# A change to a kernel

A Trainium2 kernel in raw Bass. Each change is traced through the code before it is run; then its result is given, and at the end why.

## The inputs

From the reference program:

~~~python
kernel_name = 'mk_gnn_ffn_d2_gnn_r8_4d6b20'
~~~

The reference program's inputs, by name, type and shape:

~~~text
x: float32 [1250, 512]
src: int32 [21250]
dst: int32 [21250]
L0_gnn_W: float32 [512, 512]
L0_gnn_b: float32 [512]
L0_gnn_gamma: float32 [512]
L0_gnn_beta: float32 [512]
L0_ffn_Wq: float32 [512, 1024]
L0_ffn_bq: float32 [1024]
L0_ffn_keys: float32 [8, 2, 256, 64]
L0_ffn_w_down: float32 [65536, 512]
L0_ffn_w_up: float32 [65536, 512]
L1_gnn_W: float32 [512, 512]
L1_gnn_b: float32 [512]
L1_ffn_W: float32 [8, 512, 512]
~~~

## The kernel

This version passes the check below. Parts that the changes do not touch are left out, as marked.

~~~python
from contextlib import ExitStack
import numpy as np
import concourse.bass as bass
from concourse import mybir
F32 = mybir.dt.float32
F16 = mybir.dt.float16
I32 = mybir.dt.int32
I16 = mybir.dt.int16
U32 = mybir.dt.uint32
ALU = mybir.AluOpType
ACT = mybir.ActivationFunctionType
AX = mybir.AxisListType
P = 128
N = 1250
D = 512
E = 21250
NT = -(-N // P)
NPAD = NT * P
LAST = N - (NT - 1) * P
FT = D // P
H = 8
NK = 256
HK = H * 8
EPS = 1e-5
BPS = 4
# ... lines 26 to 30 left out
CHUNKS = [(0, 512), (512, 512), (1024, N - 1024)]
CODE_CHUNKS = [(0, 512), (512, 512), (1024, NPAD - 1024)]
GS = 2
NG = HK // GS
# ... lines 35 to 44 left out
UNITS = [(f, c0, n) for c0, n in CHUNKS for f in range(FT)]
NU = len(UNITS)
class Places:
    def __init__(self, y_stats, y_inv, y_norm, y_copy, y_keep, queries, q_lag, scores, s_lag, m_lag, sums):
        self.y_stats, self.y_root, self.y_inv, self.y_norm, self.y_flip = y_stats, y_stats, y_inv, y_norm, y_norm
        self.y_copy, self.y_keep = y_copy, y_keep
        self.queries, self.q_copy = queries, [q + q_lag for q in queries]
        self.scores = scores
# ... lines 53 to 55 left out
        self.sums, self.best, self.place, self.codes = sums, sums + 1, sums + 2, sums + 3
        self.match, self.rows, self.index, self.exps, self.softmax = sums + 4, sums + 5, sums + 6, sums + 5, sums + 11
STEADY = Places(-36, -32, -32, -28, 2, [8 * c - 28 for c in range(4)], 4, [4 * h - 24 for h in range(H)], 4, 3, 13)
FIRST = Places(-6, -4, -3, -1, 1, [0, 2, 6, 8], 1, [2 * h + 2 for h in range(H)], 1, 1, 19)
# ... lines 60 to 65 left out
TWO_BANKS = (PAIRED - 1) * NU + 6
UNIT_MM, UNIT_ADD, WIDEN = {}, {}, {}
for p_ in range(PAIRED + 1):
    step_, add_ = (5, 6) if p_ < PAIRED - 1 else (3, 4) if p_ < PAIRED else (1, 3)
    for u_ in range(NU):
        m_ = (2 * p_ + 2) * NG + 17 + step_ * u_ if p_ < PAIRED else (NT - 1) * NG + 20 + u_
        UNIT_MM[m_], UNIT_ADD[m_ + add_] = p_ * NU + u_, p_ * NU + u_
        if u_ % FT == 0:
            WIDEN[m_ - min(step_, 3)] = 3 * p_ + u_ // FT
class Net:
    pass
def lay_out(nc, ctx, k):
    def sb(name, cols, dt=F32, rows=P):
        return ctx.enter_context(nc.sbuf_tensor(name, [rows, cols], dt))
# ... lines 80 to 83 left out
    k.outT = sb("outT", FT * NPAD)
# ... lines 85 to 87 left out
    k.qT = sb("qT", H // 2 * P)
    k.gt = sb("gt", D)
    k.h1bc = sb("h1bc", 2 * D)
    k.sca = sb("sca", 2 * NK)
    k.diag = sb("diag", DB * GS * P)
# ... lines 93 to 101 left out
    k.em = k.outT[0:NS, 0:2 * SPAN].bitcast(I32)
    k.emf = k.outT[0:NS, 2 * SPAN:4 * SPAN]
# ... lines 104 to 109 left out
    k.ohs = k.outT[:, :].bitcast(F16)
    k.ohb = k.diag[:, :].bitcast(F16)
    k.far = k.gt[:, :].bitcast(F16)
    k.dsum = k.yT[:, 0:2 * P]
    k.dg = k.outT[:, 0:NT * P]
    k.wq = k.qk[:, 0:4096]
# ... lines 116 to 122 stand in the diff
    k.upper = k.y[:, 0:P]
    k.ones1 = k.y[:, P:2 * P]
    k.xb = [k.x[:, r * NPAD:r * NPAD + ROW] for r in range(XR)]
    k.zT = [k.yT, k.gt]
    k.ident = sb("ident", P)
    k.eps = sb("eps", 1)
    k.thr = sb("thr", NT)
    k.thri = sb("thri", NT, I32)
    k.qcol = sb("qcol", 2, rows=NS)
    k.qcoli = sb("qcoli", 1, I32, rows=NS)
    k.lt = sb("lt", 2 * NT, rows=NT)
    k.iota8 = sb("iota8", 8)
    k.iota8h = sb("iota8h", 8, F16)
    k.iota8i = sb("iota8i", 8, I32)
    k.bins = sb("bins", BINS - 1)
    k.par = sb("par", 4 * FT + H)
    k.mm = sb("mm", 2, rows=NS)
    k.ov = k.big[0:NS, 2304:2304 + 4 * NT]
    k.lh = sb("lh", 4, rows=NT)
    k.row = sb("row", 3 * NT, rows=1)
    k.bnd = sb("bnd", 3 * NT, I32, rows=1)
# ... lines 144 to 147 left out
    k.degin = sb("degin", NT)
    k.deg = sb("deg", 3 * NT)
    k.dsq = sb("dsq", 3 * NT)
    k.dri = sb("dri", 3 * NT)
    k.comb = sb("comb", NT)
    k.bst = sb("bst", FT * 3 * 6)
# ... lines 154 to 159 stand in the diff
    k.hco = sb("hco", 2)
    k.yco = sb("yco", 4)
    k.top = sb("top", 2 * HK)
    k.topi = sb("topi", 2 * HK, U32)
    k.topf = sb("topf", 2 * HK, F16)
    k.best = sb("best", HK)
    k.pos = sb("pos", HK, U32)
    k.posab = sb("posab", 2 * HK, U32)
    k.posf = sb("posf", 2 * HK, F16)
    k.iab = sb("iab", 2 * HK)
    k.pick = sb("pick", 2 * H * 64)
    k.all = k.pick[:, 0:H * 64]
    k.sc = [k.sca[:, :], k.pick[:, H * 64:2 * H * 64]]
    k.pickh = k.pick[:, 0:H * 64].bitcast(F16)
    k.idx = [sb(f"idx{b}", HK, I32) for b in range(2)]
    k.sm = sb("sm", HK)
    k.ex = k.sm
    k.ssum = sb("ssum", 2 * H)
    k.prob = sb("prob", 2 * HK)
    k.inner = sb("inner", HK)
    def piece(at, n):
        return k.pick[:, at:at + n]
    k.gtb = piece(0, NT * (BINS - 1))
    k.mem = piece(80, NT)
    k.sel = piece(96, NT * BINS)
    k.rank = piece(176, NT * BINS)
    k.cnt = piece(256, (NT + 1) * BINS)
    k.cmp = piece(344, BINS * NT)
    k.tiles = piece(424, BINS)
    k.base = piece(432, BINS)
    k.lt8 = piece(440, BINS * BINS)
    k.posn = piece(504, NT)
    k.binf = piece(520, SLOTS)
    k.cmps = piece(544, SLOTS * BINS)
    k.iotas = piece(704, SLOTS)
    k.iotasi = piece(724, SLOTS).bitcast(I32)
    k.bini = piece(744, SLOTS).bitcast(I32)
    k.posi = piece(764, NT).bitcast(I32)
    k.ids = piece(774, NT).bitcast(I32)
    k.oid = [piece(784 + r, 1).bitcast(I32) for r in range(XR)]
    k.used = piece(790, 1)
    k.less = piece(791, 1)
    k.begun = piece(792, ROUNDS)
    k.fullf = piece(802, 1)
    k.rounds = piece(804, 2).bitcast(I32)
    k.last_full = piece(806, 1).bitcast(I32)
    def ps(name, cols, dt=F32):
        return ctx.enter_context(nc.psum_tensor(name, [P, cols], dt))
    k.acc = [ps(f"acc{s}", 3 * 512) for s in range(2)]
    k.tr = [ps(f"tr{s}", 512) for s in range(2)]
    banks = [k.acc[s][:, b * 512:(b + 1) * 512] for s in range(2) for b in range(3)]
    k.TK = [k.tr[0][:, :], k.tr[1][:, :]]
    k.YT = banks[1]
    k.G = [banks[0], banks[1]]
    k.ZB = banks[0:2]
    k.RK = banks[4:6]
    k.Q = banks[1]
    k.S = k.acc[1][:, 0:1024].rearrange("p (c n) -> p c n", c=2)
    k.slot = [k.big[:, s * 1024:(s + 1) * 1024] for s in range(16)]
    k.slot += [k.AT[:, NT * NPAD // 2 + s * 1024:NT * NPAD // 2 + (s + 1) * 1024] for s in range(RING * GS - 16)]
    k.few = k.AT[:, 0:NT * NPAD // 2].bitcast(I16)
# ... lines 221 to 226 stand in the diff
        k.nc = nc
        lay_out(nc, ctx, k)
        def sem(name):
            return ctx.enter_context(nc.semaphore(name))
        k.consts = sem("consts")
        k.stage_zero = sem("stage_zero")
# ... lines 233 to 237 left out
        k.par_in = sem("par_in")
# ... lines 239 to 268 left out
        k.dinvB_ready = sem("dinvB_ready")
        k.agg_ready = sem("agg_ready")
        k.aggT_done = sem("aggT_done")
        k.out_ready = sem("out_ready")
        k.outT_done = sem("outT_done")
        k.bnvar_ready = sem("bnvar_ready")
# ... lines 275 to 280 stand in the diff
        k.y_kept = sem("y_kept")
        k.sc_ready = sem("sc_ready")
        k.unlooped = sem("unlooped")
        k.few_ready = sem("few_ready")
        k.wide_ready = sem("wide_ready")
        k.g_ready = sem("g_ready")
        k.g_used = sem("g_used")
        k.tk_ready = sem("tk_ready")
        k.x1_done = sem("x1_done")
# ... lines 290 to 297 left out
        k.qT_done = sem("qT_done")
        k.s_ready = sem("s_ready")
        k.topk_done = sem("topk_done")
        k.idx_ready = sem("idx_ready")
        k.exp_in = sem("exp_in")
# ... lines 303 to 349 left out
def sync_program(sp, k):
# ... lines 351 to 360 left out
    sp.dma_start(k.x[0:LAST, (NT - 1) * D:NT * D], k.x_d[(NT - 1) * P:N, :]).then_inc(k.x_in, 16)
    sp.wait_ge(k.stage_zero, 1)
    zeros = k.zs_d.rearrange("(p t) c -> p (t c)", p=P)
    for c0 in range(0, SLOTS * ROW, 2 * NPAD):
        n = min(2 * NPAD, SLOTS * ROW - c0)
        sp.dma_start(zeros[:, c0:c0 + n], k.stage[:, 0:n]).then_inc(k.cleared, 16)
    sp.dma_start(k.w0.rearrange("p (f n) -> p f n", n=D),
                 k.w0t_d.rearrange("(f p) n -> p f n", p=P)).then_inc(k.w_in, 16)
    sp.dma_start(k.par[:, :], k.par_d).then_inc(k.par_in, 16)
    sp.dma_start(k.wq.rearrange("p (f n) -> p f n", n=H * P),
                 k.wq_d.rearrange("(f p) n -> p f n", p=P)).then_inc(k.wq_in, 16)
    sp.dma_start(k.keys, k.keys_d).then_inc(k.keys_in, 16)
    sp.wait_ge(k.grp_done, NT * NG + RING)
    sp.wait_ge(k.x2_done, NT)
    sp.dma_start(k.b1, k.b1_d.partition_broadcast(P)).then_inc(k.b1_in, 16)
    for f in range(FT):
# ... lines 377 to 395 left out
    for r in range(XR):
        sp.wait_ge(k.stored[r], landed[0 if r < XR // 2 else 1])
        sp.sem_inc(k.finished, 1)
def pool_program(pool, k):
    pool.memset(k.ei, NO_NODE).then_inc(k.edges_pre, 1)
    pool.memset(k.x[:, (NT - 1) * D:NT * D], 0.0).then_inc(k.xpad, 1)
    pool.memset(k.ident[:, :], 0.0)
# ... lines 403 to 405 left out
    pool.memset(k.eps[:, :], EPS)
# ... lines 407 to 411 left out
    pool.affine_select(out=k.ident[:, :], in_=k.ident[:, :], compare_op=ALU.not_equal, fill=1.0, base=0,
# ... lines 413 to 419 left out
    pool.tensor_copy(k.iota8h[:, :], k.iota8i[:, :])
    pool.drain()
    pool.tensor_scalar(k.qcol[:, 0:1], k.qcoli[:, :], -FAR, None, ALU.add)
    pool.tensor_scalar(k.qcol[:, 1:2], k.qcoli[:, :], 1.0, None, ALU.add)
    pool.tensor_scalar(k.bins[:, :], k.iota8[:, 0:BINS - 1], 0.5, -1.5, ALU.mult, ALU.add)
# ... lines 425 to 432 stand in the diff
            if n == 8:
                pool.wait_ge(k.few_ready, 1)
            for s in range(GS):
                j = g * GS + s
                pool.indirect_dma_start(
                    out=k.slot[r * GS + s], out_offset=None, in_=k.wdu_d,
                    in_offset=bass.IndirectOffsetOnAxis(ap=k.idx[i % 2][:, j:j + 1], axis=0),
# ... lines 440 to 452 left out
    for t in range(NT):
        tile_ = k.x[:, t * D:(t + 1) * D]
        pool.tensor_tensor(tile_, tile_, k.b1, ALU.add).then_inc(k.xb_ready, 1)
    pool.wait_ge(k.g_ready, (PAIRED + 2) * NU)
    pool.tensor_scalar(k.zxv[:, :, 2 * D:ROW], k.ids.unsqueeze(2), -1.0, ID0, ALU.mult, ALU.add)
# ... lines 458 to 463 left out
    def store(m, r):
        pool.wait_ge(k.x4_done, m + 3)
        pool.sem_inc(k.x4_seen, 1)
        pool.indirect_dma_start(out=k.out_d, out_offset=bass.IndirectOffsetOnAxis(ap=k.oid[r], axis=0),
                                in_=k.xb[r][:, D:2 * D], in_offset=None, bounds_check=N - 1,
# ... lines 469 to 478 left out
def act_program(act, k):
    copy = ACT.Copy
    act.wait_ge(k.consts, 1)
    act.wait_ge(k.edgeT_ready, 1)
    for c, table in enumerate((k.key, k.neg)):
        ins = act.activation(table.rearrange("p (q b) -> p b q", b=BPS),
                             k.tr[c][:, 0:BPS * NS].rearrange("p (b q) -> p b q", b=BPS), copy)
    ins.then_inc(k.edgeT_done, 1)
    act.wait_ge(k.row_ready, 1)
    act.activation(k.row[:, :], k.tr[0][0:1, 0:3 * NT], copy).then_inc(k.lh_ready, 1)
    def near(t, n, shift):
        q = k.nc.s_assert_within(act.snap(n + shift), 0, NS - 1,
                                 skip_runtime_bounds_check_because="first <= n < end, so lo <= q < hi <= NS")
        half = act.snap((n & 1) * (BPS * P))
        quarter = act.snap((n & 3) * (BPS * P))
        act.wait_ge(k.oh_used, n * BPS + BPS)
        for b in range(BPS):
            act.activation(k.far[:, bass.ds(half + b * P, P)], k.iota[:, NPAD + t * P:NPAD + (t + 1) * P], ACT.Abs,
                           bias=k.neg[:, bass.ds(q * BPS + b, 1)])
        act.drain()
        act.activation(k.ohb[:, bass.ds(quarter, BPS * P)], k.far[:, bass.ds(half, BPS * P)], ACT.Relu, bias=k.ones[:, 0:1],
                       scale=-1.0).then_inc(k.ohb_ready, 1)
    def keep_counts(t):
        at = k.AT[:, :].rearrange("p (j c) -> p j c", c=NPAD)
        act.wait_ge(k.acc_ready, t + 1)
        act.activation(at[:, :, t * P:(t + 1) * P], k.acc[t % 2][:, 0:NPAD].rearrange("p (j c) -> p j c", c=P),
                       copy).then_inc(k.at_done, 1)
# ... lines 506 to 515 left out
    def degree_roots(t0, t1, n):
        act.wait_ge(k.degs_ready, n)
        act.activation(k.dsq[:, 0:2 * NT].rearrange("p (c t) -> p c t", c=2)[:, :, t0:t1],
                       k.deg[:, 0:2 * NT].rearrange("p (c t) -> p c t", c=2)[:, :, t0:t1],
                       ACT.Sqrt).then_inc(k.degsq_ready, 1)
    act.wait_ge(k.stats0, 1)
    act.activation(k.rs[:, 0:NT], k.mv[:, NT:2 * NT], ACT.Sqrt, bias=k.eps[:, :]).then_inc(k.sd0_ready, 1)
# ... lines 523 to 527 left out
    act.activation(k.dinvB[:, 0:512], k.tr[0][:, :], copy)
    act.activation(k.dinvB[:, 512:1024], k.tr[1][:, :], copy).then_inc(k.dinvB_ready, 1)
    act.wait_ge(k.dinvB_psum, 2)
    act.activation(k.dinvB[:, 1024:NPAD], k.tr[0][:, 0:NPAD - 1024], copy).then_inc(k.dinvB_ready, 1)
    act.wait_ge(k.dego_ready, 1)
    act.activation(k.dsq[:, 2 * NT:3 * NT], k.deg[:, 2 * NT:3 * NT], ACT.Sqrt).then_inc(k.degosq_ready, 1)
    for t in range(NT):
        act.wait_ge(k.unlooped, t + 1)
        act.activation(k.few[:, t * NPAD:(t + 1) * NPAD] if t else k.few0, k.AT[:, t * NPAD:(t + 1) * NPAD], copy)
# ... lines 537 to 556 stand in the diff
    def x_root(i):
        act.wait_ge(k.xvar_ready, i + 1)
        act.activation(k.tsd[:, 1:2], k.tmv[:, 3:4], ACT.Sqrt, bias=k.eps[:, :]).then_inc(k.xsd_ready, 1)
    def copy_yT(i):
        act.wait_ge(k.yt_ready, i + 1)
        act.activation(k.yT[:, :], k.YT, copy).then_inc(k.yT_done, 1)
    def y_norm(i):
        act.wait_ge(k.yco_ready, i + 1)
        act.activation(k.y[:, :], k.x[:, i * D:(i + 1) * D], ACT.Identity, bias=k.yco[:, i % 2 * 2 + 1:i % 2 * 2 + 2],
                       scale=k.yco[:, i % 2 * 2:i % 2 * 2 + 1]).then_inc(k.y_ready, 1)
# ... lines 567 to 572 stand in the diff
        act.wait_ge(k.q_ready, 4 * i + c + 1)
        if 2 * c + i * H >= 4:
            act.wait_ge(k.s_ready, i * H + 2 * c - 2)
        for h in (2 * c, 2 * c + 1):
            act.activation(k.qT[:, (h % 4) * P:(h % 4 + 1) * P], k.Q[:, (h % 4) * P:(h % 4 + 1) * P], ACT.Identity,
                           bias=k.par[:, 4 * FT + h:4 * FT + h + 1]).then_inc(k.qT_done, 1)
    def copy_scores(i, h):
        act.wait_ge(k.s_ready, i * H + h + 1)
        if i * H + h >= 2:
            act.wait_ge(k.topk_done, i * H + h - 1)
        act.activation(k.sc[h % 2].rearrange("p (c n) -> p c n", c=2), k.S[:, :, 0:NK], copy).then_inc(k.sc_ready, 1)
    def widen(q):
        c0, n = CHUNKS[q % 3]
        if q >= 2:
            act.wait_ge(k.g_ready, (q - 1) * FT)
        for s, j in enumerate(UNIT_TILES[q // 3]):
            at = (q % 2) * 1024 + s * 512
            ins = act.activation(k.wide[:, at:at + n], k.few[:, j * NPAD + c0:j * NPAD + c0 + n], copy)
        ins.then_inc(k.wide_ready, 1)
    def x_norm(i):
# ... lines 593 to 595 left out
        act.activation(k.h1[i % 3], k.x[:, i * D:(i + 1) * D], ACT.Identity, bias=k.hco[:, 1:2],
                       scale=k.hco[:, 0:1]).then_inc(k.ht_ready, 1)
    def exps(i):
        act.wait_ge(k.exp_in, i + 1)
        act.activation(k.ex[:, :], k.sm[:, :], ACT.Exp).then_inc(k.exp_done, 1)
    def search_step(i, at, g):
        if g == at.y_root:
            y_root(i)
        if g == at.y_norm:
            y_norm(i)
        if g == at.y_copy:
            copy_yT(i)
        if g == at.y_keep:
            keep_y(i)
        if g in at.q_copy:
            copy_q(i, at.q_copy.index(g))
        if g in at.s_copy:
            copy_scores(i, at.s_copy.index(g))
        if g == at.exps:
            exps(i)
    def tile(i):
        for g in range(NG):
# ... lines 618 to 621 left out
            for j, at, place in at_search(i, g):
                search_step(j, at, place)
            n = i * NG + g
            if n in WIDEN:
                widen(WIDEN[n])
            act.wait_ge(k.inner_ready, n + 1)
            act.wait_ge(k.grp_done, n + 1 - DB + RING)
            for s in range(GS):
                j = g * GS + s
                c = (n % DB) * GS + s
# ... lines 632 to 642 stand in the diff
        tile(i)
    x_root(NT - 1)
    x_norm(NT - 1)
    for q in range(3 * PAIRED + 3, 3 * PAIRED + 6):
        widen(q)
    with act.Fori(0, NT) as t:
        act.wait_ge(k.var4_ready, t + 1)
        act.activation(k.rs[:, bass.ds(t, 1)], k.mv[:, bass.ds(t + NT, 1)], ACT.Sqrt,
                       bias=k.eps[:, :]).then_inc(k.sd4_ready, 1)
    def copy_zT(m, par):
        act.wait_ge(k.zt_ready, m + 1)
        act.activation(k.zT[par][:, :], k.ZB[par], copy).then_inc(k.zT_done, 1)
# ... lines 655 to 663 left out
def dve_program(dve, k):
# ... lines 665 to 668 left out
    dve.tensor_scalar(k.em, k.ei, P - 1, None, ALU.bitwise_and)
    dve.drain()
    dve.tensor_reduce(k.mm[:, 0:1], k.ef[:, 0:SPAN], AX.X, ALU.min)
    dve.tensor_reduce(k.mm[:, 1:2], k.ef[:, 0:SPAN], AX.X, ALU.max)
# ... lines 673 to 678 left out
    dve.tensor_scalar(b, k.thr[0:NS, :], float(P), k.mm[:, 0:1], ALU.add, ALU.is_gt)
    dve.drain()
    dve.tensor_tensor(a, a, b, ALU.mult)
    dve.drain()
    dve.tensor_scalar(low, a, k.qcol[:, 0:1], FAR, ALU.mult, ALU.add)
    dve.tensor_scalar(high, a, k.qcol[:, 1:2], None, ALU.mult)
# ... lines 685 to 689 left out
    dve.scalar_tensor_tensor(key, es, -float(NPAD), ed, ALU.add, ALU.add)
    dve.drain()
    dve.tensor_tensor(neg, md, ed, ALU.subtract)
    dve.tensor_tensor(key, key, ms, ALU.subtract)
# ... lines 694 to 697 left out
    lo, hi, ln, pos = (k.lh[:, c:c + 1] for c in range(4))
# ... lines 699 to 720 left out
        ins = dve.bn_aggr(mv[:, t, :], k.st[:, 6 * t:6 * t + 6])
    ins.then_inc(k.stats0, 1)
    dve.wait_ge(k.edgeT_done, 1)
    def marks(t, n, shift):
        q = k.nc.s_assert_within(dve.snap(n + shift), 0, NS - 1,
                                 skip_runtime_bounds_check_because="first <= n < end, so lo <= q < hi <= NS")
        half = dve.snap((n & 1) * (BPS * NPAD))
        for c in range(BPS):
            if c % 2 == 0:
                dve.wait_ge(k.oh_used, n * BPS + c + 2 + 2 * BPS)
            dve.tensor_scalar(k.ohs[:, bass.ds(half + c * NPAD, NPAD)], k.iota[:, t * P:t * P + NPAD], k.key[:, bass.ds(q * BPS + c, 1)], None,
                              ALU.is_equal).then_inc(k.oh_ready, 1)
    def sum_counts(t):
# ... lines 734 to 736 left out
        dve.tensor_reduce(k.dsum[:, (t % 2) * P:(t % 2 + 1) * P],
                          k.AT[:, :].rearrange("p (j c) -> p c j", c=NPAD)[:, t * P:(t + 1) * P, :],
                          AX.X, ALU.add).then_inc(k.dsum_ready, 1)
# ... lines 740 to 750 left out
    def degrees(t0, t1):
        def both(table):
            return table[:, 0:2 * NT].rearrange("p (c t) -> p c t", c=2)[:, :, t0:t1]
        dve.wait_ge(k.indeg_ready, t1)
        dve.tensor_scalar(k.deg[:, t0:t1], k.tr[1][:, t0:t1], 1.0, None, ALU.add)
        dve.tensor_scalar(k.deg[:, NT + t0:NT + t1], k.tr[1][:, t0:t1], 1.0, None, ALU.max)
        dve.drain().then_inc(k.degs_ready, 1)
        if t0 == 0:
            dve.wait_ge(k.sd0_ready, 1)
            dve.reciprocal(k.rs[:, NT:2 * NT], k.rs[:, 0:NT])
        dve.wait_ge(k.degsq_ready, 1 if t0 == 0 else 2)
        dve.reciprocal(both(k.dri), both(k.dsq))
        dve.drain()
        dve.tensor_tensor(k.comb[:, t0:t1], k.rs[:, NT + t0:NT + t1], k.dri[:, t0:t1], ALU.mult)
        dve.drain()
    def scaled_rows(t):
        loops = k.AT[:, t * NPAD + t * P:t * NPAD + (t + 1) * P]
        dve.tensor_tensor(loops, loops, k.ident[:, :], ALU.add)
        dve.tensor_scalar(k.h0[:, t * D:(t + 1) * D], k.x[:, t * D:(t + 1) * D], k.mv[:, t:t + 1],
                          k.comb[:, t:t + 1], ALU.subtract, ALU.mult)
# ... lines 771 to 779 left out
    dve.tensor_scalar(k.pq[:, 0:NT], k.rs[:, NT:2 * NT], 1.0, None, ALU.add)
    dve.tensor_tensor(k.pq[:, NT:2 * NT], k.rs[:, NT:2 * NT], k.mv[:, 0:NT], ALU.mult)
    for t in range(NT):
        dve.tensor_scalar(k.dg[:, t * P:(t + 1) * P], k.ident[:, :], k.dri[:, t:t + 1], None, ALU.mult)
    dve.drain().then_inc(k.dg_ready, 1)
    dve.tensor_reduce(k.degin[:, :], k.AT[:, :].rearrange("p (j c) -> p j c", c=NPAD), AX.X, ALU.add)
    dve.drain()
    dve.tensor_scalar(k.deg[:, 2 * NT:3 * NT], k.degin[:, :], -1.0, 1.0, ALU.add, ALU.max)
    dve.drain().then_inc(k.dego_ready, 1)
    for t in range(NT):
        tile = k.x[:, t * D:(t + 1) * D]
        dve.tensor_scalar(tile, tile, k.pq[:, t:t + 1], k.pq[:, NT + t:NT + t + 1], ALU.mult, ALU.subtract)
# ... lines 792 to 828 stand in the diff
        dve.bn_stats(k.tst[:, 0:6], k.x[:, i * D:(i + 1) * D])
        dve.drain()
        dve.bn_aggr(k.tmv[:, 0:4:2], k.tst[:, 0:6]).then_inc(k.yvar_ready, 1)
    def y_inv(i):
        dve.wait_ge(k.ysd_ready, i + 1)
        inv = k.yco[:, i % 2 * 2:i % 2 * 2 + 1]
        dve.reciprocal(inv, k.tsd[:, 0:1])
        dve.drain()
        dve.scalar_tensor_tensor(k.yco[:, i % 2 * 2 + 1:i % 2 * 2 + 2], k.tmv[:, 0:1], -1.0, inv, ALU.mult,
                                 ALU.mult).then_inc(k.yco_ready, 1)
    def x_add(i):
        dve.wait_ge(k.grp_done, i * NG + NG + RING)
        tile = k.x[:, i * D:(i + 1) * D]
        dve.tensor_tensor(tile, tile, k.O[i % 2], ALU.add).then_inc(k.x2_done, 1)
    def x_stats(i):
# ... lines 844 to 846 left out
        dve.bn_aggr(k.tmv[:, 1:4:2], k.tst[:, 6:12]).then_inc(k.xvar_ready, 1)
    def x_inv(i):
        dve.wait_ge(k.xsd_ready, i + 1)
        dve.reciprocal(k.tsd[:, 3:4], k.tsd[:, 1:2])
        dve.drain()
        dve.tensor_tensor(k.hco[:, 0:1], k.tsd[:, 3:4], k.dri[:, i + 2 * NT:i + 2 * NT + 1], ALU.mult)
        dve.drain()
        dve.scalar_tensor_tensor(k.hco[:, 1:2], k.tmv[:, 1:2], -1.0, k.hco[:, 0:1], ALU.mult,
                                 ALU.mult).then_inc(k.hco_ready, 1)
    def add_unit(n):
        f, c0, cols = UNITS[n % NU]
        piece = k.agg1[:, f * NPAD + c0:f * NPAD + c0 + cols]
        bank = k.G[n % 2 if n >= TWO_BANKS else 0][:, 0:cols]
        dve.wait_ge(k.g_ready, n + 1)
        if n < NU:
            dve.tensor_copy(piece, bank).then_inc(k.g_used, 1)
        else:
            dve.tensor_tensor(piece, piece, bank, ALU.add).then_inc(k.g_used, 1)
    def maxes(i, h):
        dve.wait_ge(k.sc_ready, i * H + h + 1)
        for c in range(2):
            dve.max(k.top[:, c * HK + h * 8:c * HK + h * 8 + 8], k.sc[h % 2][:, c * NK:(c + 1) * NK])
    def finds(i, h):
        dve.drain()
        for c in range(2):
            ins = dve.max_index(k.topi[:, c * HK + h * 8:c * HK + h * 8 + 8],
                                k.top[:, c * HK + h * 8:c * HK + h * 8 + 8], k.sc[h % 2][:, c * NK:(c + 1) * NK])
        ins.then_inc(k.topk_done, 1)
    def sums():
        dve.drain()
        shape = [P, H, 8, 8]
        t1 = k.top[:, 0:HK].rearrange("p (h a) -> p h a", h=H).unsqueeze(3).to_broadcast(shape)
        t2 = k.top[:, HK:2 * HK].rearrange("p (h b) -> p h b", h=H).unsqueeze(2).to_broadcast(shape)
        dve.tensor_tensor(k.all.rearrange("p (h a b) -> p h a b", h=H, a=8), t1, t2, ALU.add)
        dve.tensor_copy(k.topf[:, :], k.topi[:, :])
    def best():
# ... lines 883 to 889 left out
    def codes():
        dve.drain()
        best = k.best[:, :].rearrange("p (h a) -> p h a", a=8)
        dve.tensor_tensor(k.sm[:, :].rearrange("p (h a) -> p h a", a=8), best,
                          best[:, :, 0:1].to_broadcast([P, H, 8]), ALU.subtract).then_inc(k.exp_in, 1)
# ... lines 895 to 903 left out
    def rows():
# ... lines 905 to 908 left out
    def index(i):
# ... lines 910 to 912 left out
        dve.scalar_tensor_tensor(k.idx[i % 2][:, :], k.iab[:, 0:HK], float(NK), k.iab[:, HK:2 * HK],
                                 ALU.mult, ALU.add).then_inc(k.idx_ready, 1)
    def softmax(i):
        dve.wait_ge(k.exp_done, i + 1)
        ex = k.ex[:, :].rearrange("p (h a) -> p h a", a=8)
        dve.tensor_reduce(k.ssum[:, 0:H], ex, AX.X, ALU.add)
        dve.drain()
        dve.reciprocal(k.ssum[:, H:2 * H], k.ssum[:, 0:H])
        dve.drain()
        dve.tensor_tensor(k.prob[:, (i % 2) * HK:(i % 2 + 1) * HK].rearrange("p (h a) -> p h a", a=8), ex,
                          k.ssum[:, H:2 * H].unsqueeze(2).to_broadcast([P, H, 8]), ALU.mult)
        dve.drain()
    def search_step(i, at, g):
        if g == at.y_stats:
            y_stats(i)
        if g == at.y_inv:
            y_inv(i)
        if g in at.maxes:
            maxes(i, at.maxes.index(g))
        if g in at.finds:
            finds(i, at.finds.index(g))
        if g == at.sums:
            sums()
        if g == at.best:
            best()
        if g == at.place:
            place()
        if g == at.codes:
            codes()
        if g == at.match:
            match()
        if g == at.rows:
            rows()
        if g == at.index:
            index(i)
        if g == at.softmax:
            softmax(i)
    def tile(i):
        for g in range(NG):
            n = i * NG + g
# ... lines 953 to 960 left out
            for j, at, place_ in at_search(i, g):
                search_step(j, at, place_)
# ... lines 963 to 966 left out
            for s in range(GS):
                j = g * GS + s
                row = k.slot[r * GS + s][:, 0:D]
                ins = dve.tensor_tensor_reduce(
                    out=row, in0=row, in1=k.Y[i % 2],
# ... lines 972 to 981 stand in the diff
    for i in range(NT):
        tile(i)
    for n in range(NT * NG, NT * NG + 4):
        if n in UNIT_ADD:
            add_unit(UNIT_ADD[n])
# ... lines 987 to 992 left out
    def normed_row(t):
        dve.wait_ge(k.sd4_ready, t + 1)
        dve.reciprocal(k.rs[:, NT + t:NT + t + 1], k.rs[:, t:t + 1])
        dve.drain()
        dve.tensor_scalar(k.zx[t][:, 0:D], k.zx[t][:, D:2 * D], k.mv[:, t:t + 1], k.rs[:, NT + t:NT + t + 1],
                          ALU.subtract, ALU.mult)
    for t in range(NT):
        dve.wait_ge(k.g1_ready, t + 1)
        dve.wait_ge(k.xb_ready, t + 1)
        dve.scalar_tensor_tensor(k.zx[t][:, D:2 * D], k.tr[t % 2][:, :], k.dri[:, NT + t:NT + t + 1],
                                 k.x[:, t * D:(t + 1) * D], ALU.mult, ALU.add).then_inc(k.x3_done, 1)
# ... lines 1004 to 1007 left out
        else:
            dve.wait_ge(k.e_consts, 1)
            dve.tensor_tensor(k.lt8.rearrange("p (a b) -> p a b", a=BINS),
                              k.iota8[:, :].unsqueeze(1).to_broadcast([P, BINS, BINS]),
                              k.iota8[:, :].unsqueeze(2).to_broadcast([P, BINS, BINS]), ALU.is_lt)
        dve.drain()
        dve.bn_aggr(mv[:, t, :], k.st[:, 6 * t:6 * t + 6]).then_inc(k.var4_ready, 1)
# ... lines 1015 to 1017 left out
    dve.tensor_tensor(gtb, k.bins[:, :].unsqueeze(1).to_broadcast([P, NT, BINS - 1]),
                      k.zxv[:, :, 0:1].to_broadcast([P, NT, BINS - 1]), ALU.is_lt)
    dve.drain()
    dve.tensor_reduce(k.mem, gtb, AX.X, ALU.add)
    dve.drain()
    sel = k.sel.rearrange("p (t b) -> p t b", t=NT)
    dve.tensor_tensor(sel, k.iota8[:, :].unsqueeze(1).to_broadcast([P, NT, BINS]),
                      k.mem.unsqueeze(2).to_broadcast([P, NT, BINS]), ALU.is_equal).then_inc(k.sel_ready, 1)
# ... lines 1026 to 1028 left out
    for t in range(NT):
        dve.tensor_tensor(k.cnt[:, (t + 1) * BINS:(t + 2) * BINS], k.cnt[:, t * BINS:(t + 1) * BINS],
                          k.RK[1][:, t * BINS:(t + 1) * BINS], ALU.add)
# ... lines 1032 to 1077 left out
    dve.sem_inc(k.x4_done, 2)
# ... lines 1079 to 1086 left out
def pe_program(pe, k):
    ident = k.ident[:, :]
# ... lines 1089 to 1091 left out
        ins = pe.transpose(k.acc[0][0:NT, c * NS:(c + 1) * NS], k.ov[:, (2 + c) * NT:(3 + c) * NT],
                           k.ident[0:NS, 0:NS])
# ... lines 1094 to 1103 left out
    pe.matmul(k.tr[0][0:1, NT:3 * NT], k.lh[:, 2:3], k.lt[:, :], start=True, stop=True).then_inc(k.row_ready, 1)
    pe.wait_ge(k.bounds_ready, 2)
    pe.sem_inc(k.oh_used, 4 * BPS)
# ... lines 1107 to 1110 left out
    def counts(t):
        acc = k.acc[t % 2]
# ... lines 1113 to 1116 left out
        def step(n_step, begin):
            half = pe.snap((n_step & 1) * (BPS * NPAD))
            quarter = pe.snap((n_step & 3) * (BPS * P))
            pe.wait_ge(k.ohb_ready, n_step + 1)
            for b in range(BPS):
                pe.wait_ge(k.oh_ready, n_step * BPS + b + 1)
                for c0, n in CODE_CHUNKS:
                    ins = pe.matmul(acc[:, c0:c0 + n], k.ohb[:, bass.ds(quarter + b * P, P)],
                                    k.ohs[:, bass.ds(half + b * NPAD + c0, n)],
# ... lines 1126 to 1132 left out
        for c0, n in CODE_CHUNKS:
            ins = pe.matmul(acc[:, c0:c0 + 1], k.zero[:, 0:P], k.zero[:, 0:1], start=False, stop=True)
# ... lines 1135 to 1139 left out
    def piece(f, s, t, c0, n):
        return pe.matmul(k.acc[s][:, c0:c0 + n], k.h0[:, t * D + f * P:t * D + (f + 1) * P],
                         k.AT[:, t * NPAD + c0:t * NPAD + c0 + n], start=(t == 0), stop=(t == NT - 1))
    pe.wait_ge(k.at_done, NT - 1)
    for t in range(NT - 1):
        pe.wait_ge(k.h0_ready, t + 1)
        for c0, n in CHUNKS[0:2]:
            piece(0, 0, t, c0, n)
# ... lines 1148 to 1150 left out
    for t in range(NT - 1):
        piece(0, 0, t, *CHUNKS[2])
    pe.wait_ge(k.h0_ready, NT)
    for c0, n in CHUNKS:
        ins = piece(0, 0, NT - 1, c0, n)
    ins.then_inc(k.agg_ready, 1)
    pe.wait_ge(k.dg_ready, 1)
    for t in range(8):
        ins = pe.matmul(k.tr[t // 4][:, (t % 4) * P:(t % 4 + 1) * P], k.ones, k.dg[:, t * P:(t + 1) * P],
# ... lines 1160 to 1162 left out
    for t in range(8, NT):
        ins = pe.matmul(k.tr[0][:, (t - 8) * P:(t - 7) * P], k.ones, k.dg[:, t * P:(t + 1) * P],
                        start=True, stop=True)
    ins.then_inc(k.dinvB_psum, 1)
    for f in range(1, FT):
        if f >= 2:
            pe.wait_ge(k.aggT_done, f - 1)
# ... lines 1170 to 1196 stand in the diff
            ins = pe.transpose(k.YT[:, f * P:(f + 1) * P], k.y[:, f * P:(f + 1) * P], ident)
        ins.then_inc(k.yt_ready, 1)
    def queries(i, c):
        pe.wait_ge(k.yT_done, i + 1)
        if c:
            pe.wait_ge(k.qT_done, i * H + 2 * c)
        for h in (2 * c, 2 * c + 1):
            for f in range(FT):
                ins = pe.matmul(k.Q[:, (h % 4) * P:(h % 4 + 1) * P],
                                k.wq[:, f * H * P + h * P:f * H * P + (h + 1) * P],
                                k.yT[:, f * P:(f + 1) * P], start=(f == 0), stop=(f == FT - 1))
        ins.then_inc(k.q_ready, 1)
    def scores(i, h):
        pe.wait_ge(k.qT_done, i * H + h + 1)
        if i * H + h:
            pe.wait_ge(k.sc_ready, i * H + h)
        for c in range(2):
            half = slice(64 * c, 64 * c + 64)
            ins = pe.matmul(k.S[:, c, 0:NK], k.qT[half, (h % 4) * P:(h % 4 + 1) * P],
                            k.keys[half, h * NK:(h + 1) * NK], start=True, stop=True)
        ins.then_inc(k.s_ready, 1)
    def unit(n):
        f, c0, cols = UNITS[n % NU]
# ... lines 1220 to 1223 left out
        q = n // FT
        pe.wait_ge(k.wide_ready, q + 1)
        for s, j in enumerate(tiles):
# ... lines 1227 to 1230 left out
    def search_step(i, at, g):
        if g == at.y_flip:
            flip_y(i)
        if g in at.queries:
            queries(i, at.queries.index(g))
        if g in at.scores:
            scores(i, at.scores.index(g))
    def tile(i):
        for g in range(NG):
            for j, at, place in at_search(i, g):
                search_step(j, at, place)
            n = i * NG + g
# ... lines 1243 to 1245 left out
            for s in range(GS):
                row = k.slot[(n % RING) * GS + s][:, D:2 * D]
                c = ((n % DB) * GS + s) * P
                ins = pe.matmul(k.O[i % 2], k.diag[:, c:c + P], row,
                                start=(g == 0 and s == 0), stop=(g == NG - 1 and s == GS - 1))
            ins.then_inc(k.grp_done, 1)
# ... lines 1252 to 1261 stand in the diff
    for i in range(NT):
        tile(i)
    for u in range(NU):
        unit((PAIRED + 1) * NU + u)
    pe.wait_ge(k.g_used, (PAIRED + 2) * NU)
    pe.wait_ge(k.x2_done, NT)
    pe.wait_ge(k.w1_in, 16 * FT)
    for t in range(NT):
        if t >= 2:
            pe.wait_ge(k.x3_done, t - 1)
        for f in range(FT):
            ins = pe.matmul(k.tr[t % 2][:, :], k.agg1[:, f * NPAD + t * P:f * NPAD + (t + 1) * P],
                            k.w1[f], start=(f == 0), stop=(f == FT - 1))
# ... lines 1275 to 1281 left out
    def flip_z(m, r, use):
        pe.wait_ge(k.loaded[r], use * 16 + 16)
        for f in range(FT):
            ins = pe.transpose(k.ZB[r % 2][:, f * P:(f + 1) * P], k.xb[r][:, f * P:(f + 1) * P], ident)
        ins.then_inc(k.zt_ready, 1)
    def expert(m, r):
# ... lines 1288 to 1290 left out
        for f in range(FT):
            ins = pe.matmul(k.tr[r % 2][:, :], k.zT[r % 2][:, f * P:(f + 1) * P],
                            k.big[:, bass.ds(b * (FT * D) + f * D, D)], start=(f == 0), stop=(f == FT - 1))
# ... lines 1294 to 1337 left out
~~~

## The check

Each version is built for the chip and then run in the instruction-level simulator with its race detector on. The run must end, and the outputs must be finite and agree with the reference within bounds. A version can fail by a data race, a semaphore race, a deadlock, NaN or inf, wrong values, a read of memory that it has not written, or a refusal by the build. The simulator fills memory that was never written with NaN and refuses most reads of bytes that still belong to an earlier tile.

## Change 1, to the kernel above

~~~diff
--- before.py
+++ after.py
@@ -116,7 +116,6 @@
     k.keys = k.qk[:, 4096:6144]
     k.h1 = [k.gt[:, :], k.h1bc[:, 0:D], k.h1bc[:, D:2 * D]]
     k.agg1 = k.outT
-    k.gtt = [k.gt, k.diag]
     k.w1 = [k.qT[:, 0:D], k.sca[:, 0:D], k.diag[:, 0:D], k.diag[:, D:2 * D]]
     k.zx = [k.AT[:, t * ROW:(t + 1) * ROW] for t in range(NT)]
     k.zxv = k.AT[:, 0:NT * ROW].rearrange("p (t c) -> p t c", c=ROW)
@@ -154,6 +153,7 @@
     k.bmv = sb("bmv", 2 * FT)
     k.bsd = sb("bsd", FT)
     k.bsc = sb("bsc", 2 * FT)
+    k.bnm = sb("bnm", FT)
     k.tst = sb("tst", 12)
     k.tmv = sb("tmv", 4)
     k.tsd = sb("tsd", 4)
@@ -221,6 +221,8 @@
     k.few0 = k.wide[:, 0:NPAD // 2].bitcast(I16)
     k.Y = [banks[2], banks[5]]
     k.O = [k.tr[0][:, :], k.tr[1][:, :]]
+    k.early = [k.tr[0][:, :], k.tr[1][:, :], banks[2], banks[0]]
+    k.S1 = [banks[0][:, 0:NK], banks[5][:, 0:NK]]
 def program(nc, x_d, src_d, dst_d, w0t_d, par_d, wq_d, keys_d, wdu_d, w1_d, b1_d, we_d, out_d):
     k = Net()
     with ExitStack() as ctx:
@@ -275,6 +277,7 @@
         k.bnsd_ready = sem("bnsd_ready")
         k.bn_ready = sem("bn_ready")
         k.gelu_done = sem("gelu_done")
+        k.at_free = sem("at_free")
         k.ht_ready = sem("ht_ready")
         k.hco_ready = sem("hco_ready")
         k.yco_ready = sem("yco_ready")
@@ -425,8 +428,11 @@
     pool.drain().then_inc(k.consts, 1)
     pool.memset(k.stage, 0.0).then_inc(k.stage_zero, 1)
     for i in range(NT):
-        pool.wait_ge(k.idx_ready, i + 1)
         for g in range(NG):
+            if g == 0:
+                pool.wait_ge(k.idx_ready, i + 2 if i else 1)
+            if i == 0 and g == NG // 2:
+                pool.wait_ge(k.idx_ready, 2)
             n = i * NG + g
             r = n % RING
             pool.wait_ge(k.grp_done, n + 1)
@@ -537,20 +543,26 @@
         act.drain()
     act.activation(k.few[:, 0:NPAD], k.few0, copy).then_inc(k.few_ready, 1)
     act.wait_ge(k.par_in, 16)
-    for o in range(FT):
-        act.wait_ge(k.out_ready, o + 1)
-        act.activation(k.outT[:, o * NPAD:o * NPAD + N], k.acc[o % 2][:, 0:N], ACT.Identity,
-                       bias=k.par[:, o:o + 1]).then_inc(k.outT_done, 1)
-    act.wait_ge(k.bnvar_ready, 1)
-    act.activation(k.bsd[:, :], k.bmv[:, FT:2 * FT], ACT.Sqrt, bias=k.eps[:, :]).then_inc(k.bnsd_ready, 1)
-    act.wait_ge(k.bn_ready, 1)
-    def gelu(i, par):
-        if i > 1:
-            act.wait_ge(k.tk_ready, i - 1)
-        for o in range(FT):
-            ins = act.activation(k.gtt[par][:, o * P:(o + 1) * P], k.outT[:, o * NPAD + i * P:o * NPAD + (i + 1) * P],
-                                 ACT.Gelu, bias=k.bsc[:, FT + o:FT + o + 1], scale=k.bsc[:, o:o + 1])
-        ins.then_inc(k.gelu_done, 1)
+    def out_row(o):
+        for c, (c0, n) in enumerate(CHUNKS):
+            act.wait_ge(k.out_ready, 3 * o + c + 1)
+            act.activation(k.outT[:, o * NPAD + c0:o * NPAD + c0 + n], k.acc[o % 2][:, c0:c0 + n], ACT.Identity,
+                           bias=k.par[:, o:o + 1]).then_inc(k.outT_done, 1)
+        act.wait_ge(k.bnvar_ready, o + 1)
+        act.activation(k.bsd[:, o:o + 1], k.bmv[:, FT + o:FT + o + 1], ACT.Sqrt,
+                       bias=k.eps[:, :]).then_inc(k.bnsd_ready, 1)
+        act.wait_ge(k.bn_ready, o + 1)
+    def gelu(o, i0, i1):
+        piece = k.outT[:, o * NPAD + i0 * P:o * NPAD + i1 * P]
+        act.activation(piece, piece, ACT.Gelu, bias=k.bsc[:, FT + o:FT + o + 1],
+                       scale=k.bsc[:, o:o + 1]).then_inc(k.gelu_done, 1)
+    for o in range(FT - 1):
+        out_row(o)
+        gelu(o, 0, NT)
+    out_row(FT - 1)
+    gelu(FT - 1, 0, 1)
+    gelu(FT - 1, 1, 4)
+    gelu(FT - 1, 4, NT)
     def y_root(i):
         act.wait_ge(k.yvar_ready, i + 1)
         act.activation(k.tsd[:, 0:1], k.tmv[:, 2:3], ACT.Sqrt, bias=k.eps[:, :]).then_inc(k.ysd_ready, 1)
@@ -567,6 +579,10 @@
     def keep_y(i):
         if i >= 2:
             act.wait_ge(k.inner_ready, (i - 1) * NG)
+        elif i:
+            act.wait_ge(k.topk_done, H)
+        else:
+            act.wait_ge(k.x1_done, 4)
         act.activation(k.Y[i % 2], k.x[:, i * D:(i + 1) * D], ACT.Identity, bias=k.yco[:, i % 2 * 2 + 1:i % 2 * 2 + 2],
                        scale=k.yco[:, i % 2 * 2:i % 2 * 2 + 1]).then_inc(k.y_kept, 1)
     def copy_q(i, c):
@@ -632,11 +648,19 @@
                 ins = act.activation(k.diag[:, c * P:(c + 1) * P], k.ident[:, :], ACT.Relu,
                                      scale=k.inner[:, j:j + 1])
             ins.then_inc(k.diag_ready, 1)
-    gelu(0, 0)
-    for g in range(FIRST.y_root, FIRST.exps + 1):
-        search_step(0, FIRST, g)
-    for i in range(1, NT):
-        gelu(i, i % 2)
+    def first_scores(h):
+        act.wait_ge(k.s_ready, h + 1)
+        if h >= 4:
+            act.wait_ge(k.topk_done, h - 3)
+        act.activation(k.sc[h // 2 % 2].rearrange("p (c n) -> p c n", c=2), k.S[:, :, 0:NK], copy).then_inc(k.sc_ready, 1)
+    y_root(0)
+    y_norm(0)
+    copy_yT(0)
+    for c in range(4):
+        copy_q(0, c)
+        first_scores(2 * c)
+    keep_y(0)
+    exps(0)
     for g in range(FIRST.y_root, 0):
         search_step(1, FIRST, g)
     for i in range(NT):
@@ -792,37 +816,44 @@
     dve.wait_ge(k.degosq_ready, 1)
     dve.reciprocal(k.dri[:, 2 * NT:3 * NT], k.dsq[:, 2 * NT:3 * NT])
     dve.wait_ge(k.dinvB_ready, 2)
-    for f in range(FT):
+    def scaled_sums(f):
         dve.wait_ge(k.agg_ready, f + 1)
         dve.tensor_tensor(k.aggT[:, f * NPAD:f * NPAD + N], k.acc[f % 2][:, 0:N], k.dinvB[:, 0:N],
                           ALU.mult).then_inc(k.aggT_done, 1)
-    for t in range(NT):
+    def unloop(t):
+        dve.wait_ge(k.at_free, t + 1)
         loops = k.AT[:, t * NPAD + t * P:t * NPAD + (t + 1) * P]
         dve.tensor_tensor(loops, loops, k.ident[:, :], ALU.subtract).then_inc(k.unlooped, 1)
+    for f in range(FT - 1):
+        scaled_sums(f)
+    for t in range(NT - 1):
+        unloop(t)
+    scaled_sums(FT - 1)
+    unloop(NT - 1)
     dve.memset(k.outT[:, :].rearrange("p (o c) -> p o c", c=NPAD)[:, :, N:NPAD], 0.0)
     bmv = k.bmv[:, :].rearrange("p (c o) -> p o c", c=2)
+    dve.wait_ge(k.par_in, 16)
     for o in range(FT):
-        dve.wait_ge(k.outT_done, o + 1)
         for c, (c0, n) in enumerate(CHUNKS):
+            dve.wait_ge(k.outT_done, 3 * o + c + 1)
             dve.bn_stats(k.bst[:, (o * 3 + c) * 6:(o * 3 + c + 1) * 6], k.outT[:, o * NPAD + c0:o * NPAD + c0 + n])
         dve.drain()
-        dve.bn_aggr(bmv[:, o, :], k.bst[:, o * 18:(o + 1) * 18])
-    dve.drain().then_inc(k.bnvar_ready, 1)
-    dve.wait_ge(k.bnsd_ready, 1)
-    dve.reciprocal(k.bsd[:, :], k.bsd[:, :])
-    dve.wait_ge(k.par_in, 16)
-    dve.drain()
-    dve.tensor_tensor(k.bsc[:, 0:FT], k.bsd[:, :], k.par[:, FT:2 * FT], ALU.mult)
-    dve.drain()
-    dve.tensor_tensor(k.bsc[:, FT:2 * FT], k.bsc[:, 0:FT], k.bmv[:, 0:FT], ALU.mult)
-    dve.drain()
-    dve.tensor_tensor(k.bsc[:, FT:2 * FT], k.par[:, 2 * FT:3 * FT], k.bsc[:, FT:2 * FT], ALU.subtract)
-    dve.drain().then_inc(k.bn_ready, 1)
-    def add_gelu(i, par):
+        dve.bn_aggr(bmv[:, o, :], k.bst[:, o * 18:(o + 1) * 18]).then_inc(k.bnvar_ready, 1)
+        dve.drain()
+        dve.tensor_scalar(k.bnm[:, o:o + 1], k.bmv[:, o:o + 1], -1.0, None, ALU.mult)
+        dve.wait_ge(k.bnsd_ready, o + 1)
+        dve.reciprocal(k.bsd[:, o:o + 1], k.bsd[:, o:o + 1])
+        dve.drain()
+        dve.tensor_tensor(k.bsc[:, o:o + 1], k.bsd[:, o:o + 1], k.par[:, FT + o:FT + o + 1], ALU.mult)
+        dve.drain()
+        dve.scalar_tensor_tensor(k.bsc[:, FT + o:FT + o + 1], k.bnm[:, o:o + 1], k.bsc[:, o:o + 1],
+                                 k.par[:, 2 * FT + o:2 * FT + o + 1], ALU.mult, ALU.add)
+        dve.drain().then_inc(k.bn_ready, 1)
+    def add_gelu(i):
         dve.wait_ge(k.tk_ready, i + 1)
         tile = k.x[:, i * D:(i + 1) * D]
-        dve.tensor_tensor(tile, tile, k.TK[par], ALU.add).then_inc(k.x1_done, 1)
-    add_gelu(0, 0)
+        dve.tensor_tensor(tile, tile, k.early[i] if i < 4 else k.TK[i % 2], ALU.add).then_inc(k.x1_done, 1)
+    add_gelu(0)
     dve.memset(k.tmv[:, :], 1.0)
     dve.drain()
     def y_stats(i):
@@ -972,10 +1003,81 @@
                     scale=k.prob[:, (i % 2) * HK + j:(i % 2) * HK + j + 1], scalar=0.0, op0=ALU.mult, op1=ALU.add,
                     accum_out=k.inner[:, j:j + 1])
             ins.then_inc(k.inner_ready, 1)
-    for g in range(FIRST.y_stats, FIRST.softmax + 1):
-        search_step(0, FIRST, g)
-    for i in range(1, NT):
-        add_gelu(i, i % 2)
+    def first_pair(h):
+        dve.wait_ge(k.sc_ready, h // 2 + 1)
+        both = k.sc[h // 2 % 2]
+        for c in range(2):
+            dve.max(k.top[:, c * HK + h * 8:c * HK + h * 8 + 8], both[:, c * NK:(c + 1) * NK])
+        dve.drain()
+        for c in range(2):
+            ins = dve.max_index(k.topi[:, c * HK + h * 8:c * HK + h * 8 + 8],
+                                k.top[:, c * HK + h * 8:c * HK + h * 8 + 8], both[:, c * NK:(c + 1) * NK])
+        ins.then_inc(k.topk_done, 1)
+        h = h + 1
+        dve.wait_ge(k.s_ready, h + 1)
+        for c in range(2):
+            dve.max(k.top[:, c * HK + h * 8:c * HK + h * 8 + 8], k.S1[c])
+        dve.drain()
+        for c in range(2):
+            ins = dve.max_index(k.topi[:, c * HK + h * 8:c * HK + h * 8 + 8],
+                                k.top[:, c * HK + h * 8:c * HK + h * 8 + 8], k.S1[c])
+        ins.then_inc(k.topk_done, 1)
+    def first_half(b):
+        hh = H // 2
+        at, n = b * hh * 8, hh * 8
+        heads = slice(at, at + n)
+        dve.drain()
+        shape = [P, hh, 8, 8]
+        every = k.all[:, b * hh * 64:(b + 1) * hh * 64]
+        t1 = k.top[:, at:at + n].rearrange("p (h a) -> p h a", h=hh).unsqueeze(3).to_broadcast(shape)
+        t2 = k.top[:, HK + at:HK + at + n].rearrange("p (h b) -> p h b", h=hh).unsqueeze(2).to_broadcast(shape)
+        dve.tensor_tensor(every.rearrange("p (h a b) -> p h a b", h=hh, a=8), t1, t2, ALU.add)
+        rows_of = k.topf[:, 2 * at:2 * (at + n)]
+        dve.tensor_copy(rows_of.rearrange("p (c j) -> p c j", c=2),
+                        k.topi[:, :].rearrange("p (c j) -> p c j", c=2)[:, :, heads])
+        dve.drain()
+        for h in range(b * hh, (b + 1) * hh):
+            dve.max(k.best[:, h * 8:h * 8 + 8], k.all[:, h * 64:(h + 1) * 64])
+        dve.drain()
+        for h in range(b * hh, (b + 1) * hh):
+            dve.max_index(k.pos[:, h * 8:h * 8 + 8], k.best[:, h * 8:h * 8 + 8], k.all[:, h * 64:(h + 1) * 64])
+        dve.drain()
+        places = slice(2 * at, 2 * (at + n))
+        dve.tensor_scalar(k.posab[:, 2 * at:2 * at + n], k.pos[:, heads], 3, None, ALU.logical_shift_right)
+        dve.tensor_scalar(k.posab[:, 2 * at + n:2 * (at + n)], k.pos[:, heads], 7, None, ALU.bitwise_and)
+        dve.drain()
+        dve.tensor_copy(k.posf[:, places], k.posab[:, places])
+        dve.drain()
+        marked = k.pickh[:, 8 * 2 * at:8 * 2 * (at + n)]
+        dve.tensor_tensor(marked.rearrange("p (j a) -> p j a", a=8),
+                          k.posf[:, places].unsqueeze(2).to_broadcast([P, 2 * n, 8]),
+                          k.iota8h[:, :].unsqueeze(1).to_broadcast([P, 2 * n, 8]), ALU.is_equal)
+        dve.drain()
+        marked4 = marked.rearrange("p (h j a) -> p h j a", h=2 * hh, a=8)
+        dve.tensor_tensor(marked4, marked4, rows_of.rearrange("p (h a) -> p h a", a=8).unsqueeze(2)
+                          .to_broadcast([P, 2 * hh, 8, 8]), ALU.mult)
+        dve.drain()
+        dve.tensor_reduce(k.iab[:, places], marked.rearrange("p (j a) -> p j a", a=8), AX.X, ALU.add)
+        dve.drain()
+        dve.scalar_tensor_tensor(k.idx[0][:, heads], k.iab[:, 2 * at:2 * at + n], float(NK),
+                                 k.iab[:, 2 * at + n:2 * (at + n)], ALU.mult, ALU.add).then_inc(k.idx_ready, 1)
+    y_stats(0)
+    y_inv(0)
+    for i in range(1, 4):
+        add_gelu(i)
+    first_pair(0)
+    first_pair(2)
+    first_half(0)
+    first_pair(4)
+    first_pair(6)
+    first_half(1)
+    sums_of = k.best[:, :].rearrange("p (h a) -> p h a", a=8)
+    dve.tensor_tensor(k.sm[:, :].rearrange("p (h a) -> p h a", a=8), sums_of,
+                      sums_of[:, :, 0:1].to_broadcast([P, H, 8]), ALU.subtract).then_inc(k.exp_in, 1)
+    dve.sem_inc(k.sc_ready, H // 2)
+    softmax(0)
+    for i in range(4, NT):
+        add_gelu(i)
     dve.drain()
     for g in range(FIRST.y_stats, 0):
         search_step(1, FIRST, g)
@@ -1170,27 +1272,35 @@
         for t in range(NT):
             for c0, n in CHUNKS:
                 ins = piece(f, f % 2, t, c0, n)
-        ins.then_inc(k.agg_ready, 1)
+            if f == FT - 1 and t < NT - 1:
+                ins.then_inc(k.at_free, 1)
+        if f < FT - 1:
+            ins.then_inc(k.agg_ready, 1)
+    ins.then_inc(k.agg_ready, 1)
+    pe.sem_inc(k.at_free, 1)
     pe.wait_ge(k.w_in, 16)
     for o in range(FT):
         pe.wait_ge(k.aggT_done, FT - 1 if o == 0 else FT)
         if o >= 2:
-            pe.wait_ge(k.outT_done, o - 1)
+            pe.wait_ge(k.outT_done, 3 * (o - 1))
         for f in range(FT):
             if f == FT - 1:
                 pe.wait_ge(k.aggT_done, FT)
             for c0, n in CHUNKS:
                 ins = pe.matmul(k.acc[o % 2][:, c0:c0 + n], k.w0[:, f * D + o * P:f * D + (o + 1) * P],
                                 k.aggT[:, f * NPAD + c0:f * NPAD + c0 + n], start=(f == 0), stop=(f == FT - 1))
-        ins.then_inc(k.out_ready, 1)
-    def flip_gelu(i, par):
-        pe.wait_ge(k.gelu_done, i + 1)
-        if i > 1:
-            pe.wait_ge(k.x1_done, i - 1)
-        for o in range(FT):
-            ins = pe.transpose(k.TK[par][:, o * P:(o + 1) * P], k.gtt[par][:, o * P:(o + 1) * P], ident)
-        ins.then_inc(k.tk_ready, 1)
-    flip_gelu(0, 0)
+                if f == FT - 1:
+                    ins.then_inc(k.out_ready, 1)
+    def flip_gelu(i, bank, rows):
+        for o in rows:
+            ins = pe.transpose(bank[:, o * P:(o + 1) * P], k.outT[:, o * NPAD + i * P:o * NPAD + (i + 1) * P], ident)
+        return ins
+    pe.wait_ge(k.gelu_done, FT - 1)
+    for i in range(4):
+        flip_gelu(i, k.early[i], range(FT - 1))
+    for i in range(4):
+        pe.wait_ge(k.gelu_done, FT + 1 if i else FT)
+        flip_gelu(i, k.early[i], range(FT - 1, FT)).then_inc(k.tk_ready, 1)
     def flip_y(i):
         pe.wait_ge(k.y_ready, i + 1)
         for f in range(FT):
@@ -1252,10 +1362,28 @@
     pe.wait_ge(k.wq_in, 16)
     pe.wait_ge(k.keys_in, 16)
     pe.sem_inc(k.grp_done, RING)
-    for g in range(FIRST.y_flip, FIRST.scores[-1] + 1):
-        search_step(0, FIRST, g)
-    for i in range(1, NT):
-        flip_gelu(i, i % 2)
+    def first_scores(h):
+        pe.wait_ge(k.qT_done, h + 1)
+        if h == 1:
+            pe.wait_ge(k.x1_done, 4)
+        elif h % 2:
+            pe.wait_ge(k.topk_done, h - 1)
+        elif h:
+            pe.wait_ge(k.sc_ready, h // 2)
+        for c in range(2):
+            half = slice(64 * c, 64 * c + 64)
+            ins = pe.matmul(k.S1[c] if h % 2 else k.S[:, c, 0:NK], k.qT[half, (h % 4) * P:(h % 4 + 1) * P],
+                            k.keys[half, h * NK:(h + 1) * NK], start=True, stop=True)
+        ins.then_inc(k.s_ready, 1)
+    flip_y(0)
+    for c in range(4):
+        queries(0, c)
+        first_scores(2 * c)
+        first_scores(2 * c + 1)
+    pe.wait_ge(k.gelu_done, FT + 2)
+    for i in range(4, NT):
+        pe.wait_ge(k.x1_done, max(i - 1, 4))
+        flip_gelu(i, k.TK[i % 2], range(FT)).then_inc(k.tk_ready, 1)
     pe.wait_ge(k.x1_done, NT)
     for g in range(FIRST.y_flip, 0):
         search_step(1, FIRST, g)
~~~

### Trace

1. Hunks in order.
- `k.gtt` is removed; `k.bnm` (FT columns) is added.
- `k.early` = tr0, tr1, banks[2], banks[0]; `k.S1` = banks[0][:, 0:256], banks[5][:, 0:256].
- New semaphore `at_free`.
- Pool: `idx_ready` waits are shifted by one, and tile 0 waits twice.
- ACT: per-chunk `outT` copy, per-row batch norm, Gelu in place in `outT`; `keep_y` gains waits; `first_scores` copies even heads only.
- DVE: `unloop` gated by `at_free`; per-row statistics; `first_pair` and `first_half`; `sem_inc(k.sc_ready, H // 2)`.
- PE: `at_free` increments, `out_ready` per chunk, transposes from `outT` into `k.early`, odd heads into `k.S1`.

2. `at_free` increments. For f=3 and t=0..8 the last chunk's matmul carries `ins.then_inc(k.at_free, 1)`, giving 1..9. For t=9 the matmul carries `agg_ready`, and the tenth increment is `pe.sem_inc(k.at_free, 1)`, a standalone instruction.
- The Trainium skill, page "PSUM — Partial Sum Buffer", warns that a sequencer-side increment after a matmul fires once the matmul is dispatched, not completed. It also states that matmuls complete in program order.
- So the tenth increment can land while earlier matmuls are still running. TensorE's queue is 64 deep and f=3 holds only 30 matmuls, so it can land before several of the attached increments.

3. Does `unloop(NT - 1)` suffer? It waits `at_free >= 10`, but `scaled_sums(FT - 1)` stands before it on DVE and waits `agg_ready >= 4`, attached to the last matmul. Tile 9 is safe through that wait.

4. Does `unloop(t)` for t=0..8 suffer? It waits `dve.wait_ge(k.at_free, t + 1)` and then writes `k.AT[:, t*1280 + t*128 : ...]`.
- For t=8 the count 9 is meant as nine matmul increments. It is also met by the increments of t=0..7 (8) plus the early `sem_inc` (1).
- In that case DVE subtracts the identity at columns 8·1280+1024.., while `piece(3, 1, 8, 1024, 226)` may still be reading those columns.
- The same holds lower down: value 1 can be the `sem_inc` alone if the sequencer runs far ahead.
- No PE wait lies between the f=3 matmuls and the `sem_inc`. The only wait in the loop, `aggT_done >= f - 1`, precedes them. On DVE, the wait before the `unloop` loop is `agg_ready >= 3`, which covers f=2 only.
- The waits for 1..9 can therefore be met by different sets of increments, and the write to `AT` loses its order after the matmul's read.
- Is the unchanged `pe.sem_inc(k.grp_done, RING)` the same case? It is issued before any matmul that increments `grp_done`, so no attached increment is pending when it fires. The new one follows nine pending increments.

5. `out_ready`/`outT_done`. Each row o gives 3 increments in chunk order. ACT waits 3o+c+1. For o=0, c=0 ACT reads bank 0 of acc0 while PE writes banks 1 and 2, since each chunk starts at a 512-column boundary and these are separate banks. PE at o=2 waits 3 (row 0 copied) and at o=3 waits 6. These match.
- Overwriting acc by o=0 follows `aggT_done >= 3` (f=2 read of acc0), and o=1 follows 4.

6. Batch norm. DVE for row o: `bn_stats` waits 3o+c+1, `bn_aggr` raises `bnvar_ready` to o+1, ACT's Sqrt raises `bnsd_ready`, and DVE's drain raises `bn_ready`.
- `bnm` is written after a drain and read after two more.
- bias = −mean·scale + beta, equal to the old subtraction.
- Gelu overwrites `outT` row o after `bn_ready >= o+1`, so after the statistics reads. The pad memset on DVE precedes that drain.
- `gelu_done` runs 1,2,3 for rows 0..2, 4 for tile 0, 5 for tiles 1–3, and 6 for the rest. PE waits 3, then 4 or 5, then 6, which is consistent.

7. `k.early` banks. banks[2] and banks[0] belong to acc0, last read by the row 2 copies, which precede `gelu_done >= 3` through `bn_ready`. Row 3's matmuls write acc1, and ACT reads acc1 meanwhile; these banks are disjoint from acc0.
- `add_gelu(0..3)` wait `tk_ready` 1..4.
- `flip_y(0)` writes banks[1], which is in no `early` entry.
- Transposes are fp32 from SBUF into PSUM, legal for PE.

8. `k.S1`. Head 1 writes banks[0] after `x1_done >= 4`, which closes `early[3]`. Head 3 waits `topk_done >= 2`, head 5 waits 4 and head 7 waits 6; each is raised by the previous odd head's `max_index`.
- The two row halves write banks 0 and 5, which are different banks.
- `keep_y(0)` writes banks[2] after `x1_done >= 4`. `keep_y(1)` writes banks[5] after `topk_done >= 8`.
- `k.S` occupies banks 3 and 4 and is first written after `qT_done`, long after row 3's copies.
- Even heads: PE at h=2,4,6 waits `sc_ready` 1,2,3. ACT at h=4 waits `topk_done >= 1` before reusing `sc[0]`, and at h=6 waits 3 for `sc[1]`. These counts match.

9. `qT` reuse. `copy_q(0, 2)` waits `s_ready >= 2` before rewriting slots 0 and 1, which heads 0 and 1 read. `copy_q(0, 3)` waits 4. The values are right.

10. `sc_ready` top-up. ACT gives 4 and `dve.sem_inc(k.sc_ready, 4)` makes 8, the base for tile 1. DVE has already waited for 4 in `first_pair(6)`, so all four ACT increments precede it. PE's waits for 1..3 precede head 7, which DVE also waited on. This increment is ordered.

11. `first_half`.
- `k.all` is pick[0:512]; half b covers 256 floats.
- `marked` for b=0 is fp16 elements 0..512, which is floats 0..256, and for b=1 floats 256..512. Each overlays its own consumed half, after drains.
- `sc[1]` is pick[512:1024] and is untouched.
- `rows_of`, `posf` and `iab` all use the order (c, h, a) over 64 entries, so the index arithmetic agrees.
- `idx_ready` reaches 2 for tile 0 and i+2 for tile i. Pool group g<16 reads columns 0..31 after 1, and g=16 onward after 2.

12. Deadlock check. PE head 1 needs `x1_done >= 4`. DVE reaches `add_gelu(1..3)` after `y_inv(0)`, and their `tk_ready` increments are issued before `flip_y`. Tiles 4..9 flip with waits 4,4,5,…,8, and DVE adds them after `softmax(0)`, whose `exps(0)` on ACT needs only DVE's `exp_in`. No cycle forms. The pool loop tail is partly left out.

13. Weighing. Steps 5–12 close. The open fault is step 4: the standalone `pe.sem_inc(k.at_free, 1)` is unordered with nine pending matmul increments, so waits 1..9 are ambiguous on any schedule analysis. The race on `AT` is a consequence and comes second, needing the early firing to be seen. The forecast is a semaphore race on `at_free`.

Verdict before the run: it fails with a semaphore race (chance of passing: 30 in 100).

### Result

The version failed with a semaphore race.

~~~text
SemaphoreRace: PE (I-13988) increments semaphore 147:at_free from 9 to 10 and is not ordered after DVE (I-8348)'s wait for it >= 1, which can be met by PE (I-13960) (incremented it to 1) and also by this update: on hardware the wait may pass after either.
~~~

## Trying a fix

Step 4 found it: `pe.sem_inc(k.at_free, 1)` is PE I-13988, the update from 9 to 10 that can also satisfy DVE I-8348's wait for 1 instead of matmul I-13960. The tenth count is redundant, since `scaled_sums(FT - 1)` waits for all four `agg_ready`, so both it and its wait go.

~~~diff
--- before.py
+++ after.py
@@ -822,5 +822,6 @@
                           ALU.mult).then_inc(k.aggT_done, 1)
     def unloop(t):
-        dve.wait_ge(k.at_free, t + 1)
+        if t < NT - 1:
+            dve.wait_ge(k.at_free, t + 1)
         loops = k.AT[:, t * NPAD + t * P:t * NPAD + (t + 1) * P]
         dve.tensor_tensor(loops, loops, k.ident[:, :], ALU.subtract).then_inc(k.unlooped, 1)
@@ -1278,5 +1279,4 @@
             ins.then_inc(k.agg_ready, 1)
     ins.then_inc(k.agg_ready, 1)
-    pe.sem_inc(k.at_free, 1)
     pe.wait_ge(k.w_in, 16)
     for o in range(FT):
~~~

Only nine matmul increments remain on `at_free`, in PE completion order, and the waits ask for 1 to 9. Tile 9 stays safe because `agg_ready >= 4` sits on the last matmul and DVE waits for it first. The `sc_ready` top-up is ordered by DVE's own wait for 4. The remaining risk is a race the first fault hid, likely in left-out placements such as `k.wide`, now written while the last row of sums still runs. Chance of passing: 77 in 100.

The patched version passed the check.

The check confirms the patched version in the simulator only; it was not run on a chip. The patch cures the fault: no uncompleted matmul can be counted, and every tile keeps a wait that covers its read. It gives up only the tenth count, so the early `unloop` of tiles 0 to 8 stays. No other printed place needs mending. The forecast's doubt about `k.wide` was a guess at left-out lines, and no race appeared there.

## Why change 1 failed

The deciding rule is in the Trainium skill, page "PSUM — Partial Sum Buffer": a sequencer operation waits only until earlier matmuls are dispatched, while an attached increment fires on completion. An uncounted increment that can stand in for a counted one is safe only when ordered after the wait or after the counted increments, and the `sem_inc` was neither.

Before the change, `agg_ready >= 4` stood before the subtraction for every tile.

A chip can be harmed: with the early count, `unloop(t)` may subtract `k.ident` from `k.AT` before the matmul that reads tile t's diagonal block has finished, which drops self-loops from the sum (not run).

The trace in hindsight. Step 4 decided it, on the rule set down in step 2. Step 3 named the `agg_ready >= 4` wait on which the repair relies. The data race on `k.AT` that step 13 put second was not run on its own; the check reported none in the patched version, where only attached increments of `at_free` remain. The patch leaves the lines of steps 5 to 12 unchanged, and the check passed with them, in the simulator only. Step 12 and the `grp_done` comparison in step 4 rested partly on left-out lines.

To carry over. When a change adds a standalone `sem_inc` to a semaphore that other instructions also increment, check for each wait that does not count it that it is ordered after that wait or after the increments which the wait counts. With neither, the wait can be met early if that increment can stand in for a counted one. Program order after attached increments on the same engine is not such an order, because they fire on completion.
